# A change to a kernel

A Trainium2 kernel in raw Bass. Each change is traced through the code before it is run; then its result is given, and at the end why.

## The kernel

This version passes the check below. Parts that the changes do not touch are left out, as marked.

~~~python
from contextlib import ExitStack
import numpy as np
import concourse.bass as bass
from concourse import mybir
F32 = mybir.dt.float32
F16 = mybir.dt.float16
ALU = mybir.AluOpType
ACT = mybir.ActivationFunctionType
AX = mybir.AxisListType
N = 2708
D = 256
P = 128
# ... lines 13 to 16 left out
CW = 452
NC = CH * CW
# ... lines 19 to 46 left out
_ROWS = {}
_at = 0
for _name, _n in (("router_b", E0), ("L1_b1", D), ("L1_b2", D), ("L1_b3", D), ("gate_b", E1), ("bg", E1),
                  ("bias", E1), ("gb", E3), ("sb3", D)):
    _ROWS[_name] = (_at, _n)
    _at += _n
NROWS = _at
# ... lines 54 to 61 left out
def build(nc, io):
    ctx = ExitStack()
    with ctx:
        def sb(name, shape, dt=F32):
            return ctx.enter_context(nc.sbuf_tensor(name, shape, dt))
        def sem(name):
# ... lines 68 to 70 left out
        XX = sb("XX", [P, KT * D])
# ... lines 72 to 77 left out
        XH = XX[:, 0:NP].bitcast(F16).rearrange("p (f n) -> p f n", f=FT)
        XL = XX[:, NP:2 * NP].bitcast(F16).rearrange("p (f n) -> p f n", f=FT)
        HAh = R2[:, 0:KT * HS // 2].bitcast(F16).rearrange("p (k d) -> p k d", d=HS)
        HAl = R2[:, KT * HS // 2:KT * (HS + D) // 2].bitcast(F16).rearrange("p (k d) -> p k d", d=D)
        HBh = XX[:, 0:KT * P].bitcast(F16).rearrange("p (k d) -> p k d", d=D)
        HBl = XX[:, KT * P:KT * D].bitcast(F16).rearrange("p (k d) -> p k d", d=D)
# ... lines 84 to 89 left out
        yg2 = BIG[:, YG:YG + 2048].rearrange("p (u a n) -> p u a n", u=4, a=2)
        gbe = BIG[:, YG:YG + 1536].rearrange("p (l w n) -> p l w n", l=3, w=2)
        etmp = BIG[:, YG + 1536:YG + 2048].rearrange("p (u n) -> p u n", u=2)
# ... lines 93 to 99 stand in the diff
        many_f = sb("many_f", [P, 4])
        cnt = sb("cnt", [P, KT])
        bits = sb("bits", [P, 4, 1], U32)
        room = sb("room", [P, 2, 1])
# ... lines 104 to 113 stand in the diff
        lt = sb("lt", [P, P], F16)
        one2 = sb("one2", [P, P], F16)
        ident16 = sb("ident16", [P, P], F16)
# ... lines 117 to 123 stand in the diff
        lane16 = sb("lane16", [P, P], F16)
        tile16 = sb("tile16", [P, JMAX], F16)
        pos1 = sb("pos1", [P, 1])
        which = sb("which", [P, 2 * KT], F16)
# ... lines 128 to 151 left out
        ps = ctx.enter_context(nc.psum_tensor("ps", [P, 8, 512], F32))
# ... lines 153 to 170 left out
        diag = XX[:, 0:14 * P].rearrange("p (q c) -> p q c", c=P)
# ... lines 172 to 195 left out
        class Stage:
            def __init__(self, kind, **totals):
                self.kind, self.base = kind, {}
                for n, total in totals.items():
                    key = (kind, n)
                    if key not in sems:
                        sems[key], counts[key] = sem(f"{kind}_{n}"), 0
# ... lines 203 to 214 left out
        class Own:
            def __init__(self, name):
                self.sem, self.n = sem(name), 0
            def inc(self, op):
                op.then_inc(self.sem, 1)
                self.n += 1
                return self.n
        dv, ac, po = Own("dve_own"), Own("act_own"), Own("pool_own")
# ... lines 223 to 229 left out
            return pe.matmul(out, al, bh, start=False, stop=stop)
        LC = Stage("const", ld=0, v=0, p=0, id=0, x0=0, x1=0, x2=0, x3=0)
        small = [(cols[:, :], "cols"), (rowsf[:, :], "rows"), (b2f[:, :], "b2"), (sel2[:, :], "sel2"),
# ... lines 233 to 239 stand in the diff
            for c, (a, b) in enumerate(XCH):
                sp.dma_start(xT[:, :, 2 * a * P:2 * b * P], io["xT"][:, :, 2 * a * P:2 * b * P]).then_inc(LC[f"x{c}"], 16)
                if c == 0:
# ... lines 243 to 249 stand in the diff
            pool.iota(itmp[:, 256:257], [[1, 1]], base=1, channel_multiplier=1).then_inc(LC["p"], 1)
        def const_first(v):
            v.memset(eps[:, :], LN_EPS).then_inc(LC["v"], 1)
            v.memset(mhalf[:, :], -0.5).then_inc(LC["v"], 1)
            v.memset(HAh[:, :, D:D + 1], 1.0).then_inc(LC["v"], 1)
            v.memset(onesf[:, :], 1.0).then_inc(LC["v"], 1)
# ... lines 256 to 262 stand in the diff
            v.tensor_copy(which[:, :], itmp[:, 0:2 * KT]).then_inc(LC["v"], 1)
# ... lines 264 to 276 stand in the diff
            def __init__(self, src, hi, lo, n, width):
                self.src, self.hi, self.lo, self.n, self.width = src, hi, lo, n, width
                self.base, self.other = wblocks[0], others[0] // 4
                wblocks[0] += n
# ... lines 281 to 283 left out
            def sp(self, sp):
                for b in range(self.n):
# ... lines 286 to 288 left out
                    sp.dma_start(wstage[:, m % 4, 0:self.width], self.src[:, self.at(b)]).then_inc(WS[f"ld{m % 4}"], 16)
            def act(self, act, first=0, last=None):
                for b in range(first, self.n if last is None else last):
                    m = self.base + b
                    act.wait_ge(WS[f"ld{m % 4}"], 16 * (m // 4 - self.other) + 16)
                    act.activation(self.hi[:, self.at(b)], wstage[:, m % 4, 0:self.width], ACT.Copy).then_inc(WS["hi"], 1)
            def pool(self, pool):
                for b in range(self.n):
                    m = self.base + b
                    pool.wait_ge(WS["hi"], m + 1)
                    pool.tensor_tensor(self.lo[:, self.at(b)], wstage[:, m % 4, 0:self.width], self.hi[:, self.at(b)],
                                       ALU.subtract).then_inc(WS["lo"], 1)
        def fsplit(n):
            return BIG[:, 0:n // 2].bitcast(F16), BIG[:, n // 2:n].bitcast(F16)
        class FromMemory:
            def __init__(self, i, hi, lo, n):
                self.i, self.parts, self.n, self.done = i, (hi, lo), n, []
            def sp(self, sp, sem):
                for c in range(4):
                    at = slice(c * self.n // 4, (c + 1) * self.n // 4)
                    for h in range(2):
                        sp.dma_start(self.parts[h][:, at], later[self.i - 1, h, :, at]).then_inc(sem, 16)
# ... lines 311 to 314 left out
        class LaterWeights:
# ... lines 316 to 319 left out
            raw = XX[:, 0:6 * ST].rearrange("p (u n) -> p u n", u=6)
            cut = XX[:, 6 * ST:10 * ST].bitcast(F16).rearrange("p (u h n) -> p u h n", u=4, h=2)
# ... lines 322 to 328 left out
            def raw_weights(self, b):
                return io["f2"][:, self.at(b)] if b < self.N else io["f3"][:, self.at(b - self.N)]
# ... lines 331 to 335 left out
            def load(self, sp, s, g):
                for b in (2 * g, 2 * g + 1):
                    if b >= 6:
                        sp.wait_ge(WS["lo"], self.base + b - 5)
                    sp.dma_start(self.raw[:, b % 6, :], io["f1"][:, self.at(b)]).then_inc(s[self.LD[b % 6]], 16)
# ... lines 341 to 345 left out
            def high(self, act, s, g):
                for b in (2 * g, 2 * g + 1):
                    s.wait(act, self.LD[b % 6], 16 * (b // 6) + 16)
                    s.wait(act, f"w{b % 4}", 16 * (b // 4))
                    act.activation(self.cut[:, b % 4, 0, :], self.raw[:, b % 6, :], ACT.Copy).then_inc(WS["hi"], 1)
            def low(self, pool):
                for b in range(self.N):
                    m = self.base + b
                    pool.wait_ge(WS["hi"], m + 1)
                    pool.tensor_tensor(self.cut[:, b % 4, 1, :], self.raw[:, b % 6, :], self.cut[:, b % 4, 0, :], ALU.subtract)\
# ... lines 356 to 368 left out
        def root_act(act, q, n, s):
            k = ac.inc(act.activation(nrt[:, 5, q:q + n], mvt[:, q:q + n, 1], ACT.Ln, bias=eps[:, 0:1]))
            act.wait_ge(ac.sem, k)
            act.activation(nrt[:, 0, q:q + n], nrt[:, 5, q:q + n], ACT.Exp, scale=-0.5).then_inc(s["le"], 1)
        def root_pool(pool, q, n, s):
            k = po.inc(pool.tensor_scalar(nrt[:, 5, q:q + n], mvt[:, q:q + n, 1], LN_EPS, None, ALU.add))
            pool.wait_ge(po.sem, k)
            pool.tensor_tensor(nrt[:, 0, q:q + n], nrt[:, 5, q:q + n], mhalf[:, 0:n], ALU.pow).then_inc(s["le"], 1)
        def newton(v, q, n, last=True):
            r = nrt[:, 0, q:q + n]
            k = dv.inc(v.scalar_tensor_tensor(nrt[:, 1, q:q + n], mvt[:, q:q + n, 1], LN_EPS, r, ALU.add, ALU.mult))
            v.wait_ge(dv.sem, k)
            k = dv.inc(v.scalar_tensor_tensor(nrt[:, 2, q:q + n], nrt[:, 1, q:q + n], -0.5, r, ALU.mult, ALU.mult))
            v.wait_ge(dv.sem, k)
# ... lines 383 to 385 left out
            v.wait_ge(dv.sem, dv.inc(op))
# ... lines 387 to 390 left out
        def wait_all(v):
            v.wait_ge(dv.sem, dv.n)
# ... lines 393 to 397 left out
        def low_half(v, s, j, b):
            s.wait(v, "xh", j + 1)
            v.tensor_tensor(xtp[:, j % 2, 1, :, :], ps[:, b, :].rearrange("p (q c) -> p q c", q=4), xtp[:, j % 2, 0, :, :],
                            ALU.subtract).then_inc(s["xl"], 1)
        def aggregates(v, s, i, k):
            v.wait_ge(dv.sem, k)
# ... lines 404 to 427 left out
        class S0:
# ... lines 429 to 432 left out
            def pe(self, pe):
                s = self.st
                w = [z[:, 0:4 * D].rearrange("p (s f d) -> p f s d", s=2, f=FT) for z in (WH, WLo)]
                pe.wait_ge(LC["id"], 16)
                def turn_in(j):
                    for c, (a, b) in enumerate(XCH):
                        if j == a:
                            pe.wait_ge(LC[f"x{c}"], 16)
# ... lines 441 to 467 left out
            def act(self, act, beside):
                s = self.st
                act.preload_act_table_set("natural_log_exp_and_others")
                act.wait_ge(LC["v"], 3)
                def rows_in(i):
                    s.wait(act, "tx", i + 1)
                    act.activation(x[:, pair(i), :], bank2(2 + i % 2), ACT.Copy).then_inc(s["xe"], 1)
                rows_in(0)
                for i in range(PR + 4):
# ... lines 477 to 479 left out
                    if 0 <= j < PR:
                        s.wait(act, "mm", j + 1)
                        b = 4 + 2 * (j % 2)
                        act.activation(HAh[:, pair(j), 0:D], ps[:, b:b + 2, D:2 * D], ACT.Copy).then_inc(s["hh"], 1)
# ... lines 484 to 497 left out
            def dve(self, v, beside):
                s = self.st
                const_first(v)
                for i in range(PR + 5):
                    k = None
                    j = i - 5
                    if 0 <= j < PR:
# ... lines 505 to 507 left out
                        v.tensor_tensor(HAl[:, pair(j), :], ps[:, b:b + 2, D:2 * D], HAh[:, pair(j), 0:D], ALU.subtract)\
# ... lines 509 to 521 left out
        class C0:
# ... lines 523 to 537 left out
            def pe(self, pe, beside):
                s = self.st
                after(pe, self.experts, W[1])
                a0, n0 = _ROWS["L1_b1"]
                def linear(j):
                    s.wait(pe, "xl", j + 1)
                    s.wait(pe, "hl", j - 1)
                    for a in range(2):
                        out = ps[:, 4 + j % 2, a * D:(a + 1) * D]
# ... lines 547 to 554 stand in the diff
                        linear(i - 3)
                    if 0 <= i - 1 < PR:
                        turns(pe, s, i - 1, 2 + (i - 1) % 2)
                    if i >= 6:
                        beside.early(pe, i - 6)
            def act(self, act):
                s = self.st
                for i in range(PR + 4):
                    j = i - 4
                    if 0 <= j < PR:
                        s.wait(act, "mm", j + 1)
                        act.activation(nrow[:, pair(j), :], bank2(4 + j % 2), ACT.Copy).then_inc(s["nn"], 1)
# ... lines 567 to 578 left out
            def dve(self, v):
# ... lines 580 to 591 left out
                for i in range(PR + 5):
                    j = i - 5
                    if 0 <= j < PR:
                        s.wait(v, "hh", j + 1)
                        for a in range(2):
                            t = 2 * j + a
                            op = v.scalar_tensor_tensor(HAl[:, t, :], ps[:, 4 + j % 2, a * D:(a + 1) * D], dinv[:, t:t + 1],
                                                        HAh[:, t, 0:D], ALU.mult, ALU.subtract)
# ... lines 600 to 618 left out
        def take_two(v, s, i):
            for t in (2 * i, 2 * i + 1):
                v.wait_ge(s[f"d{t % 4}"], s.at(f"d{t % 4}") + 16 * (t // 4) + 16)
                m = LAST if t == KT - 1 else P
                k = dv.inc(v.scalar_tensor_tensor(x[0:m, t, :], yg2[0:m, t % 4, 0, :], sm[0:m, 0, t, :], x[0:m, t, :],
                                                  ALU.mult, ALU.add))
            v.wait_ge(dv.sem, k)
# ... lines 626 to 630 left out
        class C1:
            GR = -(-PR // 2)
# ... lines 633 to 686 left out
            def act(self, act, filter):
# ... lines 688 to 690 left out
                for i in range(PR + 9):
                    j = i - 8
                    if 0 <= j < PR:
                        s.wait(act, "mm", j + 1)
                        act.activation(HAh[:, pair(j), 0:D], bank2(6 + j % 2), ACT.Copy).then_inc(s["hh"], 1)
# ... lines 696 to 704 left out
                    if 0 <= j < PR and (j % 2 == 1 or j == PR - 1):
# ... lines 706 to 715 left out
                        act.activation(self.h2[:, g % 2, 0, :, 0:n, :], self.th[:, :, 0:n * P].rearrange("p m (t c) -> p m t c", c=P),
                                       ACT.Copy).then_inc(s["h2h"], 1)
# ... lines 718 to 723 left out
            def dve(self, v, filter):
                s = self.st
                after(v, *self.before)
                for i in range(PR + 10):
# ... lines 728 to 751 left out
                    if 0 <= j < PR and (j % 2 == 1 or j == PR - 1):
# ... lines 753 to 755 left out
                        v.tensor_tensor(self.h2[:, g % 2, 1, :, 0:n, :], self.th[:, :, 0:n * P].rearrange("p m (t c) -> p m t c", c=P),
                                        self.h2[:, g % 2, 0, :, 0:n, :], ALU.subtract).then_inc(s["h2l"], 1)
                    if i == PR + 2:
                        filter.square(v, 0)
        class C2:
# ... lines 761 to 817 left out
            def columns(self, dst, j):
                return dst[:, :, 2 * j * P:2 * (j + 1) * P].rearrange("p f (a c) -> p a f c", a=2)
            def tile(self, b):
                return ps[:, b, :].rearrange("p (a f c) -> p a f c", a=2, f=FT)
            def act(self, act):
                s = self.st
                after(act, self.experts)
                for i in range(PR + 4):
                    j = i - 4
                    if 0 <= j < PR:
                        s.wait(act, "mm", j + 1)
                        act.activation(x[:, pair(j), :], bank2(4 + j % 2), ACT.Copy).then_inc(s["hh"], 1)
                    k = {6: (0,), 7: (1, 2), 8: (3,), 9: (4, 5), 10: (6,), 11: (7,)}.get(i, ())
                    for z in k:
                        c, h = self.SPREAD[z]
                        s.wait(act, "fm", z + 1)
                        act.activation(GAT.first(h)[:, c * CW:(c + 1) * CW], ps[:, 7, 0:CW], ACT.Copy, scale=-0.8)\
                           .then_inc(s["nn"], 1)
                    j = i - 2
                    if 0 <= j < PR:
                        s.wait(act, "tx", j + 1)
                        act.activation(self.columns(xT, j), self.tile(j % 2), ACT.Copy).then_inc(s["xe"], 1)
                        s.wait(act, "t", j + 1)
                        act.activation(self.columns(XH, j), self.tile(2 + j % 2), ACT.Copy).then_inc(s["xh"], 1)
# ... lines 842 to 846 left out
            def dve(self, v):
                s = self.st
                after(v, self.experts)
                for i in range(PR + 3):
# ... lines 851 to 853 left out
                    if 0 <= j < PR:
                        s.wait(v, "xh", j + 1)
                        v.tensor_tensor(self.columns(XL, j), self.tile(2 + j % 2), self.columns(XH, j), ALU.subtract)\
# ... lines 857 to 871 left out
        class Rows:
# ... lines 873 to 891 left out
                             start=f == 0, stop=f == FT - 1)
                mm.then_inc(s["lg"], 1)
            def bias(self, pe, s):
# ... lines 895 to 902 stand in the diff
                dv.inc(v.tensor_copy(gbias[:, 0:self.E], ps[:, 7, PR * self.E:(PR + 1) * self.E]))
            def high(self, act, s, t, turned):
                s.wait(act, "rs", t + 1)
# ... lines 906 to 911 left out
                act.activation(row[:, t % 3, 0:D], yln[:, t % 4, :], ACT.Copy).then_inc(s["rh"], 1)
            def low(self, v, s, t):
                s.wait(v, "rh", t + 1)
                v.tensor_tensor(row[:, t % 3, D:2 * D], yln[:, t % 4, :], row[:, t % 3, 0:D], ALU.subtract).then_inc(s["rl"], 1)
            def away(self, act, s, t, turned):
                s.wait(act, "t", turned + t + 1)
                s.wait(act, "lg", t - 3)
                act.activation(xt[:, t % 4, :, :].rearrange("p q c -> p (q c)"), ps[:, 2 + t % 2, 0:D].bitcast(F16), ACT.Copy)\
                   .then_inc(s["xv"], 1)
                act.dma_start(xrows[t * P:(t + 1) * P, :], row[:, t % 3, :]).then_inc(s[f"sr{t % 3}"], 16)
        def statistics(v, s, t, q):
            k = stats(v, x[:, t, :], q)
            v.wait_ge(dv.sem, k)
# ... lines 925 to 929 left out
        class P0:
            def __init__(self, flow):
                self.rows = Rows(E0, 4 * D, ["router_b"])
                self.st = Stage("seq", **{f"d{4 + u}": 16 * len(range(u, KT, 3)) for u in range(3)},
                                **{f"w{u}": 16 * len(range(u, KT, 4)) for u in range(4)},
                                hi=KT, lo=KT, used=KT, ev=KT, ag=KT, le=KT, t=KT, zp=1, **Rows.totals())
# ... lines 936 to 938 left out
                self.freed = [self.st.end(n) for n in ("used", "w0", "w1", "w2", "w3")]
            def pool(self, pool):
                zero_tail(pool, self.st)
            def load(self, sp, t):
                s = self.st
                dst = aslot(4 + t % 3)
                cols = min(P, NC - t * P)
                src = io["adjT"].rearrange("(k p) i -> p k i", p=P)[:, :, t * P:t * P + cols]
                sp.dma_start(dst[:, :, 0:cols], src).then_inc(s[f"d{4 + t % 3}"], 16)
# ... lines 948 to 954 left out
            def pe(self, pe):
                s, rows = self.st, self.rows
                for t in range(KT):
# ... lines 958 to 971 left out
                    mm.then_inc(s["used"], 1)
# ... lines 973 to 975 left out
            def early_high(self, act, t, h):
                self.st.wait(act, f"d{4 + t % 3}", 16 * (t // 3) + 16)
                ks = slice(h * KT // 2, (h + 1) * KT // 2)
                op = act.activation(pslot(t % 4)[:, 0, ks], aslot(4 + t % 3)[:, ks], ACT.Copy)
# ... lines 980 to 988 left out
            def act(self, act):
                s, rows = self.st, self.rows
                def split(t):
# ... lines 992 to 994 left out
                    if t >= 4:
                        s.wait(act, "used", t - 3)
                        s.wait(act, f"w{t % 4}", 16 * (t // 4))
                    act.activation(pslot(t % 4)[:, 0], aslot(4 + t % 3), ACT.Copy).then_inc(s["hi"], 1)
# ... lines 999 to 1007 left out
            def dve(self, v):
                s, rows = self.st, self.rows
                def split(t):
                    s.wait(v, "hi", t + 1)
                    v.tensor_tensor(pslot(t % 4)[:, 1], aslot(4 + t % 3), pslot(t % 4)[:, 0], ALU.subtract).then_inc(s["lo"], 1)
                def take(t):
                    acc = ps[:, t % 2, :]
                    s.wait(v, "used", t + 1)
                    v.tensor_copy(degs[:, t:t + 1], acc[:, D:D + 1])
                    k = dv.inc(v.tensor_scalar(rdt[:, 0, t % 4:t % 4 + 1], acc[:, D:D + 1], 1.0, None, ALU.add))
                    v.wait_ge(dv.sem, k)
                    k = dv.inc(v.reciprocal(rdt[:, 1, t % 4:t % 4 + 1], rdt[:, 0, t % 4:t % 4 + 1]))
                    v.wait_ge(dv.sem, k)
# ... lines 1021 to 1037 left out
        class P1:
            def __init__(self, flow, free, kept):
                self.rows = Rows(E1, 6 * D, ["gate_b"])
                T3 = 3 * KT
                self.st = Stage("seq", **{f"d{u}": 16 * T3 // 6 for u in range(6)}, d6=16 * KT, cb=KT,
                                used=T3, e1=T3, ev=T3, ag=T3 + KT, le=T3 + KT, ny=2 * KT, xh=2 * KT, xl=2 * KT, sq=2 * KT, mm=2 * KT,
                                hh=2 * KT, hl=2 * KT, t=T3, **LATER.totals(), dg=14, gm=4, gb=4, **Rows.totals())
# ... lines 1045 to 1048 left out
                self.freed = [self.st.end(n) for n in ("used", "rl", "cb", "w0", "w1", "w2", "w3")]
                self.counted = [self.st.end("cb")]
            def sp(self, sp):
                s = self.st
                after(sp, self.free, self.kept)
                for n in range(3 * KT + 3):
                    if n < 6:
                        self.flow.st.wait(sp, "ta", (2, 4, 6, 8, 9, 10)[n])
                    s.wait(sp, "used", n - 5)
# ... lines 1058 to 1064 left out
                    if n == 2 or n % 3 == 2 and n > 5:
                        c = max(n - 5, 0) // 3
                        s.wait(sp, "cb", c)
                        sp.dma_start(BIG[:, 6 * SLOT:7 * SLOT], io["adj"][c * P:(c + 1) * P, :]).then_inc(s["d6"], 16)
            def early(self, pe, j):
# ... lines 1070 to 1074 left out
                for n in range(2):
                    for k in (2 * j, 2 * j + 1):
                        mm = three(pe, ps[:, n, :], pslot(n), k, h, l, D, k == 0, k == KT - 1)
                    if j == PR - 1:
                        mm.then_inc(s["used"], 1)
            def pe(self, pe):
# ... lines 1081 to 1098 left out
                def linear(m):
                    s.wait(pe, "sq", m + 1)
                    s.wait(pe, "hl", m - 1)
                    out = ps[:, 4 + m % 2, 0:D]
                    for f in range(FT):
# ... lines 1104 to 1111 stand in the diff
                for n in range(2, T3):
                    p, t = n // KT, n % KT
                    s.wait(pe, f"d{n % 6}", 16 * (n // 6) + 16)
# ... lines 1115 to 1143 left out
                    mm.then_inc(s["used"], 1)
# ... lines 1145 to 1147 left out
            def act(self, act):
                s, rows = self.st, self.rows
                def raw(m):
                    s.wait(act, "used", m + 1)
# ... lines 1152 to 1158 left out
                def high(m):
                    s.wait(act, "ny", m + 1)
                    s.wait(act, "t", m - 2)
                    act.activation(row[:, m % 3, 0:D], nrow[:, m % KT, :], ACT.Copy).then_inc(s["xh"], 1)
                def turned(m):
                    s.wait(act, "t", m + 1)
                    s.wait(act, "mm", m - 3)
                    act.activation(xt[:, m % 4, :, :].rearrange("p q c -> p (q c)"), ps[:, 2 + m % 2, 0:D].bitcast(F16), ACT.Copy)\
                       .then_inc(s["sq"], 1)
                for i in range(3):
# ... lines 1169 to 1175 stand in the diff
                    if m % KT and m > 2:
                        right(m - 1)
                    s.wait(act, "ag", m + 1)
# ... lines 1179 to 1202 left out
            def dve(self, v):
# ... lines 1204 to 1206 left out
                for c in [n for two in names for n in two] + ["b_gcn"]:
                    for f in range(FT):
                        a = _COLS[c] + f
# ... lines 1210 to 1216 stand in the diff
                    v.tensor_tensor(nrow[:, t, :], nrow[:, t, :], etmp[:, m % 2, :], ALU.add).then_inc(s["ev"], 1)
                    s.wait(v, "ev", m + 1)
                def right(m):
                    t, (h, l) = m % KT, self.H[m // KT + 1]
                    s.wait(v, "hh", m + 1)
                    v.scalar_tensor_tensor(l[:, t, :], ps[:, 4 + m % 2, 0:D], dinv[:, t:t + 1], h[:, t, 0:D], ALU.mult, ALU.subtract)\
                     .then_inc(s["hl"], 1)
                def norm(m, q):
                    t, i = m % KT, m // KT
                    k = dv.inc(v.scalar_tensor_tensor(yln[:, t % 4, :], nrow[:, t, :], mvt[:, q, 0:1], gbe[:, i, 0, :],
                                                      ALU.subtract, ALU.mult))
                    v.wait_ge(dv.sem, k)
# ... lines 1229 to 1234 left out
                for m in range(2 * KT):
# ... lines 1236 to 1239 left out
                    v.wait_ge(dv.sem, k)
# ... lines 1241 to 1244 left out
                    v.wait_ge(dv.sem, dv.inc(newton(v, q, 1, last=False)))
# ... lines 1246 to 1248 left out
                    v.tensor_tensor(row[:, m % 3, D:2 * D], nrow[:, t, :], row[:, m % 3, 0:D], ALU.subtract).then_inc(s["xl"], 1)
# ... lines 1250 to 1255 left out
                for t in range(KT + 1):
                    m, q = 2 * KT + t, 4 + t % 4
                    if t < KT:
                        add(m)
                        k = stats(v, nrow[:, t, :], q)
                        v.wait_ge(dv.sem, k)
# ... lines 1262 to 1265 left out
                    if t < KT:
                        s.wait(v, "le", 2 * KT + 2 * t + 1)
                        v.wait_ge(dv.sem, dv.inc(newton(v, q, 1, last=False)))
                        v.wait_ge(dv.sem, dv.inc(norm(m, q)))
                        v.wait_ge(dv.sem, dv.inc(v.tensor_tensor(x[:, t, :], x[:, t, :], nrow[:, t, :], ALU.add)))
# ... lines 1271 to 1277 left out
        class P2:
            def __init__(self, flow, free, top):
                self.rows = Rows(E1, 4 * D, ["bg", "bias"])
                self.st = Stage("seq", **{f"d{4 + u}": 16 * len(range(u, KT, 3)) for u in range(3)}, r=KT, nn=KT, zp=1,
                                hi=KT, lo=KT, used=KT, ev=KT, ag=KT, le=KT, t=KT, **Rows.totals())
# ... lines 1283 to 1285 left out
                self.freed = [self.st.end("used")]
            def sp(self, sp):
# ... lines 1288 to 1297 left out
                with sp.Else():
                    loads(io["adjT"])
            def pe(self, pe):
                s, rows = self.st, self.rows
                for t in range(KT):
# ... lines 1303 to 1306 left out
                    for k in range(KT):
                        if t == 0 and k % 2 == 0:
                            self.flow.st.wait(pe, "hl", k // 2 + 1)
                        if t == 3 and k == 2:
                            rows.bias(pe, s)
                        if t >= 3 and k == 6:
                            rows.turn(pe, s, t - 3, 0)
# ... lines 1314 to 1321 stand in the diff
            def pool(self, pool):
                s = self.st
                for t in range(KT + 1):
                    if t >= 1:
# ... lines 1326 to 1333 left out
            def first_part(self, act, t):
                s = self.st
                s.wait(act, "nn", t + 1)
                s.wait(act, "used", t - 3)
                act.activation(pslot(t % 4)[:, 0], aslot(4 + t % 3), ACT.Copy).then_inc(s["hi"], 1)
# ... lines 1339 to 1358 left out
            def dve(self, v):
                s, rows = self.st, self.rows
                def split(t):
                    s.wait(v, "hi", t + 1)
                    v.tensor_tensor(pslot(t % 4)[:, 1], aslot(4 + t % 3), pslot(t % 4)[:, 0], ALU.subtract).then_inc(s["lo"], 1)
# ... lines 1364 to 1368 left out
                for t in range(KT + 2):
                    if 1 <= t <= KT:
                        s.wait(v, "used", t)
# ... lines 1372 to 1386 left out
        class Route:
# ... lines 1388 to 1399 left out
            def sp(self, sp):
# ... lines 1401 to 1406 left out
                if self.A == 1:
                    sp.dma_start(selE, io["selE"]).then_inc(self.st["sel"], 16)
                else:
                    b2 = io["b2"][0:self.E, self.i * D:(self.i + 1) * D].rearrange("(o e) d -> o e d", o=1)
                    sp.dma_start(b2rows.rearrange("p (e d) -> p e d", d=D), b2.to_broadcast([P, self.E, D])).then_inc(self.st["sel"], 16)
# ... lines 1412 to 1460 left out
            def dve(self, v):
                s, E, A, J = self.st, self.E, self.A, self.J
                shape = [P, KT, E]
                def link(op):
                    v.wait_ge(dv.sem, dv.inc(op))
# ... lines 1466 to 1582 left out
        class Degrees:
# ... lines 1584 to 1586 left out
            def pool(self, pool):
                self.st.wait(pool, "d", 1)
                pool.tensor_tensor(dinv[:, :], degs[:, :], mhalf[:, 0:1].to_broadcast([P, KT]), ALU.pow).then_inc(self.st["r"], 1)
            def dve(self, v):
# ... lines 1591 to 1594 left out
                v.wait_ge(dv.sem, dv.inc(v.tensor_tensor(dtmp[:, 0, :], degs[:, :], dinv[:, :], ALU.mult)))
                k = dv.inc(v.scalar_tensor_tensor(dtmp[:, 1, :], dtmp[:, 0, :], -0.5, dinv[:, :], ALU.mult, ALU.mult))
                v.wait_ge(dv.sem, k)
                v.scalar_tensor_tensor(dinv[:, :], dtmp[:, 1, :], 1.5, dinv[:, :], ALU.add, ALU.mult).then_inc(s["ok"], 1)
        class Many:
# ... lines 1600 to 1611 left out
            def answer(self, v):
                s = self.st
                s.wait(v, "ar", 1)
                v.wait_ge(dv.sem, dv.inc(v.tensor_scalar(many_f[:, 2:3], many_f[:, 1:2], float(TOPK_ROWS), None, ALU.is_gt)))
                v.tensor_copy(many[:, :], many_f[0:1, 2:3]).then_inc(s["ok"], 1)
        def with_bias(v, s, e, out, both, done):
            k = dv.inc(v.tensor_tensor(out, both[:, 0:D], b2rows[:, dyn(e * D, D)], ALU.add))
            v.wait_ge(dv.sem, k)
# ... lines 1620 to 1627 left out
        class Experts0:
# ... lines 1629 to 1703 left out
            def act(self, act):
# ... lines 1705 to 1712 left out
                def hidden(j):
# ... lines 1714 to 1721 left out
                    act.activation(hh[:, u, 0:1, :], hact[:, u, 0:1, :], ACT.Copy).then_inc(s["hi"], 1)
# ... lines 1723 to 1732 left out
            def dve(self, v):
                s, J = self.st, self.J
                def low(j):
                    u = j % 2
                    s.wait(v, "hi", j + 1)
                    v.tensor_tensor(hl[:, u, 0:1, :], hact[:, u, 0:1, :], hh[:, u, 0:1, :], ALU.subtract).then_inc(s["lo"], 1)
# ... lines 1739 to 1748 left out
        class Experts:
# ... lines 1750 to 1779 left out
            def weights_high(self, act, b):
# ... lines 1781 to 1783 left out
                act.activation(LATER.cut[:, b % 4, 0, :], LATER.raw[:, b % 4, :], ACT.Copy).then_inc(s["rh"], 1)
# ... lines 1785 to 1863 left out
            def act(self, act):
# ... lines 1865 to 1872 left out
                def hidden(q):
# ... lines 1874 to 1883 left out
                    act.activation(hh2[:, u, :, :], hact2[:, u, :, :], ACT.Copy).then_inc(s["hi"], 1)
# ... lines 1885 to 1894 left out
            def dve(self, v, between=None):
# ... lines 1896 to 1899 left out
                def low(q):
                    u = q % 2
                    s.wait(v, "hi", q + 1)
                    v.tensor_tensor(hl2[:, u, :, :], hact2[:, u, :, :], hh2[:, u, :, :], ALU.subtract).then_inc(s["lo"], 1)
# ... lines 1904 to 1919 left out
        class TopRows:
# ... lines 1921 to 1930 left out
            def sp(self, sp):
                s = self.st
                with self.branch(sp):
                    with sp.Fori(0, KT) as t:
                        sp.dma_start(self.A, io["adj"][dyn(t * P, P), :]).then_inc(s["ld"], 16)
# ... lines 1936 to 1957 left out
            def dve(self, v):
# ... lines 1959 to 1962 left out
                with self.branch(v), v.Fori(0, KT) as t:
# ... lines 1964 to 1970 left out
                    v.wait_ge(s["ld"], 16 * t + 16)
# ... lines 1972 to 2008 left out
        class GAT:
# ... lines 2010 to 2023 left out
            scored = sem("scored")
# ... lines 2025 to 2034 left out
            def early_sp(self, sp, route):
                after(sp, route)
                sp.dma_start(R2[:, 0:512].rearrange("p (i d) -> p i d", i=2), io["al"]).then_inc(self.st["al"], 16)
            def scores(self, v):
# ... lines 2039 to 2062 left out
                for f in range(FT):
                    k = dv.inc(v.tensor_copy(self.reph[:, f, :, :], every[:, f, 0].to_broadcast(wide)))
                    v.wait_ge(dv.sem, k)
# ... lines 2066 to 2080 left out
            def steps(self, eng, x, body, after_step={}, first={}, near_end=None):
                n0 = KT * x
# ... lines 2083 to 2099 left out
            def pe(self, pe, near_end):
# ... lines 2101 to 2111 left out
                for x in range(3):
                    def body(n, k, u, turn):
# ... lines 2114 to 2130 left out
                        mm.then_inc(s["used"], 1)
                    self.steps(pe, x, body, first={1: turn_scores}, near_end=near_end)
            def release(self, act, x):
                s = self.st
                act.wait_ge(s["used"], KT * (x + 1))
# ... lines 2136 to 2139 left out
                for p in range(2):
                    act.activation(self.NUM[:, p, :].rearrange("p (c n) -> p c n", c=2), ps[:, 2 * p:2 * p + 2, 0:CW],
                                   ACT.Copy).then_inc(s["ev"], 1)
# ... lines 2143 to 2148 left out
            def spread(self, act, x, heads=range(HEADS)):
                s = self.st
                act.wait_ge(s["nt"], 2 * x + 2)
                for h in heads:
                    src, dst = self.halves(h)
                    for d in dst:
                        act.activation(self.IB[d, h // 2, :], self.INV[src], ACT.Copy).then_inc(s["sp"], 1)
            def act(self, act):
# ... lines 2157 to 2173 left out
                def body(n, k, u, turn):
                    if not (isinstance(n, int) and n < 2):
                        act.wait_ge(s["used"], n - 1)
# ... lines 2177 to 2179 left out
                    act.activation(self.G[:, u, 4 * HF:].rearrange("p (h c) -> p h c", h=HEADS),
                                   zp[:, dyn(HEADS * k, HEADS)].rearrange("p (h o) -> p h o", o=1).to_broadcast([P, HEADS, 32]),
                                   ACT.Copy).then_inc(s["gg"], 1)
# ... lines 2183 to 2185 left out
            def pool(self, pool):
# ... lines 2187 to 2189 left out
                def spread(x):
                    cols = slice(x * THIRD, (x + 1) * THIRD)
                    for i, tile in enumerate(self.Qb(x)):
                        q = q_dram[2 * i:2 * i + 2, cols].rearrange("(o h) n -> o h n", o=1)
                        pool.dma_start(tile, q.to_broadcast([P, 2, THIRD])).then_inc(s[f"q{x}"], 16)
# ... lines 2195 to 2200 left out
                pool.wait_ge(s["used"], 3 * KT)
                for z in (cwh, cwl):
                    pool.memset(z, 0.0).then_inc(s["pad"], 1)
            def take(self, v, x):
                s = self.st
                v.wait_ge(s["used"], KT * (x + 1))
                v.tensor_scalar(self.DEN.rearrange("p (c n) -> p c n", c=2), ps[:, 4:6, 0:CW], 1e-37, None, ALU.max)\
                 .then_inc(s["den"], 1)
            def refine(self, v, x):
# ... lines 2210 to 2213 left out
                v.scalar_tensor_tensor(self.INV, self.DEN, 2.0, self.INV, ALU.subtract, ALU.mult).then_inc(s["nt"], 1)
# ... lines 2215 to 2237 left out
            def dve(self, v):
# ... lines 2239 to 2263 left out
                link(v.tensor_tensor(er3, er3, M, ALU.subtract))
# ... lines 2265 to 2270 left out
                def body(n, k, u, turn, x):
                    v.wait_ge(s[f"a{u}"], turn * 16 + 16)
                    if not (isinstance(n, int) and n < 2):
                        v.wait_ge(s["used"], n - 1)
# ... lines 2275 to 2291 left out
        class Tail:
            GT = CW // 4
            GR = 8
# ... lines 2295 to 2308 left out
            def __init__(self, gat):
                self.ln = Stage("seq", mean=CH, d=CH, sq=CH, var=CH, sd=2 * CH, rs=CH, nt=2 * CH, y=CH, hi=CH, lo=CH, d4=32)
                self.gate = Stage("seq", lg=CH, t=CH, xv=3, cw=3, fm=3, a=12, tr=CH, rh=CH, rl=CH, gb=1, gm=1)
# ... lines 2312 to 2316 left out
            def sp(self, sp):
                n, s, out = self.ln, self.st, sem("out_done")
# ... lines 2319 to 2321 left out
                for c in range(CH):
                    s.wait(sp, "ev", c + 1)
                    sp.dma_start(io["out"][:, :, chunk(c)], xT[:, :, chunk(c)]).then_inc(out, 16)
# ... lines 2325 to 2331 left out
            def mean(self, pe, c):
# ... lines 2333 to 2337 left out
                    n.wait(pe, "d", c)
                    g.wait(pe, "rl", c // 2 * 2)
                for f in range(FT):
                    mm = pe.matmul(ps[:, self.spots(c)[0], 0:CW], meanf, xT[:, f, chunk(c)], start=f == 0, stop=f == FT - 1)
# ... lines 2342 to 2349 stand in the diff
            def var(self, pe, c):
                n = self.ln
                n.wait(pe, "sq", c + 1)
                if c > 1:
# ... lines 2354 to 2360 left out
            def pe(self, pe):
# ... lines 2362 to 2419 left out
                for c in range(CH):
# ... lines 2421 to 2436 left out
                    mm.then_inc(s["bc"], 1)
                    s.wait(pe, "ev", c)
                    for f in range(FT):
# ... lines 2440 to 2447 stand in the diff
                        first_layer(c + 1)
                    s.wait(pe, "lo", c * 9 + 9)
                    for f in range(FT):
# ... lines 2451 to 2453 left out
            def act(self, act):
# ... lines 2455 to 2467 left out
                def high(c):
                    n.wait(act, "y", c + 1)
                    act.activation(XH[:, :, chunk(c)], self.d_[:, c % 2, :, :], ACT.Copy).then_inc(n["hi"], 1)
# ... lines 2471 to 2475 left out
                def gate_high(x):
                    act.wait_ge(self.gat.st["pad"], 3)
                    for c in (2 * x, 2 * x + 1):
                        g.wait(act, "tr", c + 1)
                        act.activation(cwh[0:self.E, chunk(c)], ps[0:self.E, 5 - c % 2, 0:CW], ACT.Copy).then_inc(g["rh"], 1)
# ... lines 2481 to 2486 left out
                act.activation(self.gbias, ps[0:self.E, 6, CW:CW + 1], ACT.Copy).then_inc(g["gb"], 1)
# ... lines 2488 to 2494 left out
                g.wait(act, "gb", 1)
                spread = [(0, 7), (0, 8), (1, 0), (1, 1)]
                for c in range(CH):
                    even, more = c % 2 == 0, c // 2 + 1 < CH // 2
                    for i in range(9):
# ... lines 2500 to 2511 left out
                        act.activation(self.hi[:, i, :], src, ACT.Copy).then_inc(s["hi"], 1)
# ... lines 2513 to 2538 left out
            def dve(self, v):
                n, g, s, gat, E, GT, GR = self.ln, self.gate, self.st, self.gat, self.E, self.GT, self.GR
                shape = [GT, GR, E]
                def link(op):
                    v.wait_ge(dv.sem, dv.inc(op))
# ... lines 2544 to 2551 left out
                def scale(c):
# ... lines 2553 to 2557 left out
                    v.scalar_tensor_tensor(self.sd_[:, u, :], self.r2_[:, u, :], 3.0, self.sd_[:, u, :],
                                           ALU.subtract, ALU.mult).then_inc(n["nt"], 1)
# ... lines 2560 to 2563 left out
                def low(c):
                    n.wait(v, "hi", c + 1)
                    v.tensor_tensor(XL[:, :, chunk(c)], self.d_[:, c % 2, :, :], XH[:, :, chunk(c)], ALU.subtract).then_inc(n["lo"], 1)
                def gates(x):
# ... lines 2568 to 2582 left out
                    v.tensor_tensor(M, L, bc(m1), ALU.subtract).then_inc(g["a"], 1)
# ... lines 2584 to 2590 left out
                    v.tensor_tensor(ex, m2, m1, ALU.subtract).then_inc(g["a"], 1)
# ... lines 2592 to 2598 left out
                def gate_low(x):
                    for c in (2 * x, 2 * x + 1):
                        g.wait(v, "rh", c + 1)
                        v.tensor_tensor(cwl[0:E, chunk(c)], ps[0:E, 5 - c % 2, 0:CW], cwh[0:E, chunk(c)], ALU.subtract).then_inc(g["rl"], 1)
# ... lines 2603 to 2615 left out
                for c in range(CH):
                    even, more = c % 2 == 0, c // 2 + 1 < CH // 2
                    for i in range(9):
# ... lines 2619 to 2625 left out
                        v.tensor_tensor(self.lo[:, i, :], src, self.hi[:, i, :], ALU.subtract).then_inc(s["lo"], 1)
# ... lines 2627 to 2786 left out
    for n, E, H in ((0, E0, H0), (1, E1, H1), (2, E1, H1)):
# ... lines 2788 to 2827 left out
def kernel(**inputs):
# ... lines 2829 to 2832 left out
    io = {k[3:]: nc.dram_tensor(k, v.shape, mybir.dt.from_np(v.dtype), kind="ExternalInput").ap()
          for k, v in arrays.items()}
    io["out"] = nc.dram_tensor("out_xT", (P, FT, NC), F32, kind="ExternalOutput").ap()
# ... lines 2836 to 2839 left out
~~~

## The check

Each version is built for the chip and then run in the instruction-level simulator with its race detector on. The run must end, and the outputs must be finite and agree with the reference within bounds. A version can fail by a data race, a semaphore race, a deadlock, NaN or inf, wrong values, a read of memory that it has not written, or a refusal by the build. The simulator fills memory that was never written with NaN and refuses most reads of bytes that still belong to an earlier tile.

## Change 1, to the kernel above

~~~diff
--- before.py
+++ after.py
@@ -93,7 +93,7 @@
         gv = BIG[:, YG + 512:YG + 512 + 5 * KT * HEADS].rearrange("p (i n) -> p i n", i=5)
         selE = BIG[:, 16384:16384 + E0 * P // 2].bitcast(F16)
         b2rows = BIG[:, 16384:16384 + E1 * D]
-        rowsf = XX[0:1, 0:NROWS]
+        rowsf = XX[0:2, 0:NROWS]
         b2f = XX[:, NROWS:NROWS + 4 * D]
         itmp = XX[:, NROWS + 4 * D:NROWS + 4 * D + 512].bitcast(I32)
         many = sb("many", [1, 1], I32)
@@ -104,10 +104,11 @@
         WH = sb("WH", [P, WL], F16)
         WLo = sb("WLo", [P, WL], F16)
         cols = sb("cols", [P, NCOLS])
-        rowh = sb("rowh", [1, NROWS], F16)
-        rowl = sb("rowl", [1, NROWS], F16)
-        bgh = sb("bgh", [1, D], F16)
-        bgl = sb("bgl", [1, D], F16)
+        rowp = sb("rowp", [2, NROWS], F16)
+        rowl = XX[0:2, NROWS + 4 * D + 512:NROWS + 4 * D + 512 + NROWS // 2].bitcast(F16)
+        bgp = sb("bgp", [2, D], F16)
+        bgl = sb("bgl", [2, D], F16)
+        pick = sb("pick", [2, 2])
         b2h = sb("b2h", [P, 4, D], F16)
         b2l = sb("b2l", [P, 4, D], F16)
         sel2 = sb("sel2", [P, 2 * P], F16)
@@ -117,7 +118,7 @@
         iota = sb("iota", [1, JMAX])
         ident = sb("ident", [P, P])
         onesf = sb("onesf", [P, P])
-        ones16 = sb("ones16", [1, 512], F16)
+        ones16 = sb("ones16", [2, 512], F16)
         rev = sb("rev", [P, E0])
         eps = sb("eps", [P, 1])
         mhalf = sb("mhalf", [P, 2])
@@ -233,7 +234,7 @@
                  (lt[:, :], "lt"), (one2[:, :], "one2"), (ident16[:, :], "ident16"),
                  (iota[:, :], "iota"), (rev[:, :], "rev"), (ones16[:, :], "ones16")]
         XCH = [(0, 3), (3, 6), (6, 9), (9, 11)]
-        CONST_DVE = 17
+        CONST_DVE = 21
         LC.done = [(LC["ld"], 16 * len(small)), (LC["v"], CONST_DVE)]
         def first_loads(sp):
             sp.dma_start(ident[:, :], io["ident"]).then_inc(LC["id"], 16)
@@ -243,7 +244,8 @@
                     W[0].sp(sp)
         def const_loads(sp):
             for dst, name in small:
-                sp.dma_start(dst, io[name]).then_inc(LC["ld"], 16)
+                src = io[name].to_broadcast([2, io[name].shape[1]]) if name in ("rows", "ones16") else io[name]
+                sp.dma_start(dst, src).then_inc(LC["ld"], 16)
         def const_pool(pool):
             pool.iota(itmp[:, 0:P], [[1, P]], base=0, channel_multiplier=0).then_inc(LC["p"], 1)
             pool.iota(itmp[:, 128:128 + JMAX], [[P, JMAX]], base=DUMP + 1, channel_multiplier=1).then_inc(LC["p"], 1)
@@ -256,7 +258,7 @@
         def const_dve(v):
             v.wait_ge(LC["ld"], 16 * len(small))
             v.wait_ge(LC["p"], 3)
-            v.tensor_copy(rowh[:, :], rowsf[:, :]).then_inc(LC["v"], 1)
+            v.tensor_copy(rowp[:, :], rowsf[:, :]).then_inc(LC["v"], 1)
             v.tensor_copy(b2h[:, :, :].rearrange("p a b -> p (a b)"), b2f[:, :]).then_inc(LC["v"], 1)
             v.tensor_copy(lane16[:, :], itmp[:, 0:P]).then_inc(LC["v"], 1)
             v.tensor_copy(tile16[:, :], itmp[:, 0:JMAX]).then_inc(LC["v"], 1)
@@ -264,13 +266,19 @@
             v.tensor_copy(dump[:, :], itmp[:, 128:128 + JMAX]).then_inc(LC["v"], 1)
             v.tensor_copy(pos1[:, :], itmp[:, 256:257]).then_inc(LC["v"], 1)
             v.wait_ge(LC["v"], 11)
-            v.tensor_tensor(rowl[:, :], rowsf[:, :], rowh[:, :], ALU.subtract).then_inc(LC["v"], 1)
+            v.tensor_tensor(rowl, rowsf[:, :], rowp[:, :], ALU.subtract).then_inc(LC["v"], 1)
             v.tensor_tensor(b2l[:, :, :].rearrange("p a b -> p (a b)"), b2f[:, :],
                             b2h[:, :, :].rearrange("p a b -> p (a b)"), ALU.subtract).then_inc(LC["v"], 1)
             v.tensor_scalar(padm[:, :], pos1[:, :], float(LAST), None, ALU.is_le).then_inc(LC["v"], 1)
             v.tensor_scalar(padbig[:, :], pos1[:, :], float(LAST), 16384.0, ALU.is_gt, ALU.mult).then_inc(LC["v"], 1)
             v.memset(cnt[:, :], 0.0).then_inc(LC["v"], 1)
             v.memset(dtmp[:, :, :], 0.0).then_inc(LC["v"], 1)
+            v.tensor_scalar(pick[:, 0:1], pos1[0:2, :], -1.0, 2.0, ALU.mult, ALU.add).then_inc(LC["v"], 1)
+            v.tensor_scalar(pick[:, 1:2], pos1[0:2, :], 1.0, None, ALU.subtract).then_inc(LC["v"], 1)
+            v.wait_ge(LC["v"], CONST_DVE - 2)
+            v.tensor_scalar(rowl, rowl, pick[:, 1:2], None, ALU.mult).then_inc(LC["v"], 1)
+            v.wait_ge(LC["v"], CONST_DVE - 1)
+            v.scalar_tensor_tensor(rowp[:, :], rowp[:, :], pick[:, 0:1], rowl, ALU.mult, ALU.add).then_inc(LC["v"], 1)
         WS = Stage("w", ld0=0, ld1=0, ld2=0, ld3=0, hi=0, lo=0)
         wblocks, others = [0], [0]
         class Weights:
@@ -547,8 +555,7 @@
                         for f in range(FT):
                             mm3(pe, out, xtp[:, j % 2, 0, 2 * a + f, :], xtp[:, j % 2, 1, 2 * a + f, :],
                                 WH[:, f * D:(f + 1) * D], WLo[:, f * D:(f + 1) * D], start=f == 0)
-                        pe.matmul(out, ones16[:, 0:P], rowh[:, a0:a0 + n0], start=False, stop=False)
-                        mm = pe.matmul(out, ones16[:, 0:P], rowl[:, a0:a0 + n0], start=False, stop=True)
+                        mm = pe.matmul(out, ones16[:, 0:P], rowp[:, a0:a0 + n0], start=False, stop=True)
                     mm.then_inc(s["mm"], 1)
                 for i in range(PR + 3):
                     if 0 <= i - 3 < PR:
@@ -895,8 +902,7 @@
                 for i, r in enumerate(self.rows):
                     a, n = _ROWS[r]
                     out = ps[:, 7, PR * n:(PR + 1) * n]
-                    pe.matmul(out, ones16[:, 0:P], rowh[:, a:a + n], start=i == 0, stop=False)
-                    mm = pe.matmul(out, ones16[:, 0:P], rowl[:, a:a + n], start=False, stop=i == len(self.rows) - 1)
+                    mm = pe.matmul(out, ones16[:, 0:P], rowp[:, a:a + n], start=i == 0, stop=i == len(self.rows) - 1)
                 mm.then_inc(s["pz"], 1)
             def bias_out(self, v, s):
                 s.wait(v, "pz", 1)
@@ -1104,8 +1110,7 @@
                         w = 2 * D * (m // KT + 1) + f * D
                         mm3(pe, out, xt[:, m % 4, f, :], xt[:, m % 4, 2 + f, :], WH[:, w:w + D], WLo[:, w:w + D], start=f == 0)
                     a, n = _ROWS[f"L1_b{m // KT + 2}"]
-                    pe.matmul(out, ones16[:, 0:P], rowh[:, a:a + n], start=False, stop=False)
-                    pe.matmul(out, ones16[:, 0:P], rowl[:, a:a + n], start=False, stop=True).then_inc(s["mm"], 1)
+                    pe.matmul(out, ones16[:, 0:P], rowp[:, a:a + n], start=False, stop=True).then_inc(s["mm"], 1)
                 for j in range(self.flow.BESIDE, PR):
                     self.early(pe, j)
                 vectors()
@@ -1169,7 +1174,7 @@
                     s.wait(act, "gm", i + 1)
                     act.activation(gbe[:, i, :, :].rearrange("p w n -> p (w n)"), ps[:, 5 + i, :], ACT.Copy).then_inc(s["gb"], 1)
                 s.wait(act, "gm", 4)
-                act.activation(bgh[:, :], ps[0:1, 4, 0:D], ACT.Copy).then_inc(s["gb"], 1)
+                act.activation(bgp[:, :], ps[0:2, 4, 0:D], ACT.Copy).then_inc(s["gb"], 1)
                 for n in range(1, 2 * KT + 1):
                     m = n - 1
                     raw(m)
@@ -1210,7 +1215,9 @@
                         v.tensor_scalar(diag[:, q, :], ident[:, :], cols[:, a:a + 1], None, ALU.mult).then_inc(s["dg"], 1)
                         q += 1
                 s.wait(v, "gb", 4)
-                dv.inc(v.tensor_tensor(bgl[:, :], ps[0:1, 4, 0:D], bgh[:, :], ALU.subtract))
+                v.wait_ge(dv.sem, dv.inc(v.tensor_tensor(bgl[:, :], ps[0:2, 4, 0:D], bgp[:, :], ALU.subtract)))
+                v.wait_ge(dv.sem, dv.inc(v.tensor_scalar(bgl[:, :], bgl[:, :], pick[:, 1:2], None, ALU.mult)))
+                dv.inc(v.scalar_tensor_tensor(bgp[:, :], bgp[:, :], pick[:, 0:1], bgl[:, :], ALU.mult, ALU.add))
                 def add(m):
                     t = m % KT
                     s.wait(v, "e1", m + 1)
@@ -1314,8 +1321,7 @@
                         if t >= 3 and k == 14:
                             rows.logits(pe, s, t - 3)
                         three(pe, out, pr, k, HAh, HAl, D, k == 0, False)
-                    pe.matmul(out[:, 0:D], ones16[:, 0:P], bgh[:, :], start=False, stop=False)
-                    pe.matmul(out[:, 0:D], ones16[:, 0:P], bgl[:, :], start=False, stop=True).then_inc(s["used"], 1)
+                    pe.matmul(out[:, 0:D], ones16[:, 0:P], bgp[:, :], start=False, stop=True).then_inc(s["used"], 1)
                 for t in range(KT - 3, KT):
                     rows.turn(pe, s, t, 0)
                     rows.logits(pe, s, t)
@@ -2342,8 +2348,7 @@
                 mm.then_inc(n["mean"], 1)
             def means(self, pe):
                 a, w = _ROWS["gb"]
-                pe.matmul(ps[0:self.E, 6, CW:CW + 1], rowh[:, a:a + w], ones16[:, 0:1], start=True, stop=False)
-                pe.matmul(ps[0:self.E, 6, CW:CW + 1], rowl[:, a:a + w], ones16[:, 0:1], start=False, stop=True)\
+                pe.matmul(ps[0:self.E, 6, CW:CW + 1], rowp[:, a:a + w], ones16[:, 0:1], start=True, stop=True)\
                   .then_inc(self.gate["gm"], 1)
                 for c in range(2):
                     self.mean(pe, c)
@@ -2440,8 +2445,7 @@
                         out, fs = ps[:, 6 + f, 0:CW], slice(f * P, (f + 1) * P)
                         mm3(pe, out, b2h[:, 3, fs], b2l[:, 3, fs], cwh[:, chunk(c)], cwl[:, chunk(c)], start=True)
                         a = _ROWS["sb3"][0] + f * P
-                        pe.matmul(out, rowh[:, a:a + P], ones16[:, 0:CW], start=False, stop=False)
-                        pe.matmul(out, rowl[:, a:a + P], ones16[:, 0:CW], start=False, stop=False)
+                        pe.matmul(out, rowp[:, a:a + P], ones16[:, 0:CW], start=False, stop=False)
                     if even and more:
                         mean(c + 2)
                     if c + 1 < CH:
~~~

### Trace

1. Hunks in order.
 - Views: `rowsf` grows to `XX[0:2, 0:NROWS]`.
 - Tensors: `rowh`/`rowl` [1, NROWS] give way to `rowp` [2, NROWS]. `rowl` becomes a view of XX from word NROWS + 4 * D + 512. `bgh` becomes `bgp`, and `bgp` and `bgl` have two partitions. `pick` [2, 2] F32 is new.
 - `ones16` becomes [2, 512].
 - `CONST_DVE` goes from 17 to 21.
 - `const_loads`: "rows" and "ones16" are broadcast to two partitions.
 - `const_dve`: the copy targets `rowp`; two picks, one scaling and one merge are added on LC["v"].
 - C0 `linear`, `Rows` bias, P1 `linear`, P2, Tail `means` and the Tail output: two K=1 matmuls become one K=2 matmul (banks 4/5, 7, 4/5, `out`, 6, 6/7).
 - P1 act and dve: `bgp` is taken from `ps[0:2, 4, 0:D]`, with two further DVE ops on dv.sem.

2. Does the count on LC["v"] still close? `const_first` prints four memsets: 1 to 4. The copies `rowp`, `b2h`, `lane16`, `tile16`, `which`, `dump`, `pos1` give 5 to 11, which agrees with `v.wait_ge(LC["v"], 11)`. Then `rowl` 12, `b2l` 13, `padm` 14, `padbig` 15, `cnt` 16, `dtmp` 17. The picks make 18 and 19, and the wait is for 21 - 2 = 19. The scaling makes 20, the wait is for 20, and the merge makes 21. Each wait equals the whole number issued before it, so only full completion meets it. `LC.done` takes 21 from the same name.

3. Are same-engine reads ordered? The Trainium skill's Vector engine page says that the DRAIN does not protect a read after a write. `pick` reads `pos1` (11) behind the wait for 11. The in-place `rowl` op reads `rowl` (12) and `pick` (19) behind the wait for 19. The merge reads the scaled `rowl` behind the wait for 20. All dependent pairs have a wait between them.

4. Values. The iota has base 1 and channel multiplier 1, so `pos1` is 1 on partition 0 and 2 on partition 1. `pick[:, 0]` = -pos1 + 2 = 1, 0. `pick[:, 1]` = pos1 - 1 = 0, 1. Partition 0 of `rowp` becomes high * 1 + 0, partition 1 becomes 0 + low. Both products are exact in fp32 and the fp16 results are representable. A K=2 product with ones gives high + low, the sum that the two removed matmuls gave.

5. Is partition 1 ever NaN, which a zero factor would not remove? `rowsf` row 1 is filled by the broadcast DMA, and the copy waits for `16 * len(small)`. `ones16` row 1 is filled likewise. The source repeats with step 0, which a DMA source may do. `to_broadcast([2, n])` on an AP with a leading 1 has the same form as the `b2.to_broadcast([P, self.E, D])` load. The number of DMAs stays `len(small)`.

6. Does `rowl` fit in XX, and does it touch neighbours? KT = 22, so XX has 5632 words. NROWS is 4 * 256 = 1024 plus E0 + 3 * E1 + E3. `itmp` ends at NROWS + 1536, and `rowl` begins exactly there, with NROWS // 2 words. For expert counts summing to some dozens, it ends near word 3200. An odd NROWS would leave the view one element short; the values of E0, E1, E3 are left out. Where `wstage` lives is also left out, so an overlap there cannot be tested. Nothing printed places an early tensor in those words.

7. Later users of XX: `HBh`, `HBl`, `diag`, `LATER.raw` and `XH` cover these words. `rowl` is read only inside `const_dve`, whose last increment is counted in `LC.done`; all former late readers are matmuls that now read the separate tensor `rowp`. Some of the later writers' own wait lines are left out, but a writer behind `LC.done` is behind the merge too.

8. C0 `linear`: `lhsT` `ones16[:, 0:P]` is [2, 128], `rhs` is [2, 256]; both start at partition 0. `start=False` adds onto the `mm3` group in the bank, and `stop=True` ends it. The semaphore is on this last matmul. P1 `linear` is the same.

9. Bias rows in bank 7. With one name, i = 0 has start and stop both true. For P2's `["bg", "bias"]`, the first starts, the second stops, and both have width E1, so they share the columns. `pz` rises once after the loop.

10. `bgp`. ACT copies rows 0 and 1 of bank 4 to fp16 and makes gb 4. DVE waits for gb 4, subtracts, waits, scales by `pick[:, 1:2]`, waits, and merges. Is row 1 of bank 4 written? The matmul of `vectors()` is left out. The same gm group supplies `ps[:, 5 + i, :]` on all partitions for `gbe`, from `diag` built in the one loop that includes "b_gcn", so an all-ones stationary with 128 columns is the natural reading. It is not proved by a printed line.

11. Who holds back P2's read of `bgp`? The final merge has no direct wait, but it raises dv.n, and later `v.wait_ge(dv.sem, k)` lines in `norm` and behind the `stats` calls wait for higher counts before publishing P1's results. The former final writer, `bgl`, stood in the same place. Bank 4 is read only by the subtract, which is now waited for at once; the two added ops touch SBUF alone.

12. Tail: `rowp[:, a:a + w]` is [2, E] against `ones16[:, 0:1]`, start and stop true, output [E, 1]. The output matmul is [2, 128] by [2, 452], and 452 fp32 fit a bank. It keeps `start=False, stop=False` after `mm3` with `start=True`.

13. Legality and space. The picks are F32 [2, 1] scalars at partition 0, with operands in the same quadrant. Each DVE op has at most one PSUM input. `rowp` costs the bytes of `rowh`, the `rowl` allocation goes, and `pick` adds 8 bytes. Whether left-out lines pair `ones16[:, ...]` with a one-partition operand is not visible; every printed use was converted.

14. Weighing. No printed line gives a fault. The riskiest new access is the read of `ps[0:2, 4, 0:D]`, supported only indirectly by the full-partition `gbe` reads; next comes the new place of `rowl` in XX, closed for its own accesses by the waits for 19 and 20. The forecast is that the version passes, with the remaining doubt in the left-out lines.

Verdict before the run: it passes the check (chance of passing: 77 in 100).

### Result

The version passed the check.

## Why change 1 passed

A near version failed with a data race:

~~~text
RaceCondition: Single-core race (core 0)
READ(XX) without proper synchronization with prior op WRITE(XX) which is DVE instruction #141, but this READ is only synchronized with DVE instructions through #140.
Prior Instruction I-8830 : DVE TensorTensor wait:S[const_v]>=11 out=[dt.float16@XX_set+2168:[[11264, 2], [1, 1084]]] in=[dt.float32@XX_set:[[5632, 2], [1, 1084]], dt.float16@rowp_set:[[1084, 2], [1, 1084]]] op=AluOpType.subtract  update:S[const_v]++1
Current Instruction I-8831 : DVE TensorTensor out=[dt.float16@b2l_set:[[1024, 128], [1, 1024]]] in=[dt.float32@XX_set+1084:[[5632, 128], [1, 1024]], dt.float16@b2h_set:[[1024, 128], [1, 1024]]] op=AluOpType.subtract  update:S[const_v]++1
~~~

From that version to this one:

~~~diff
--- before.py
+++ after.py
@@ -106,5 +106,5 @@
         cols = sb("cols", [P, NCOLS])
         rowp = sb("rowp", [2, NROWS], F16)
-        rowl = XX[0:2, NROWS:NROWS + NROWS // 2].bitcast(F16)
+        rowl = XX[0:2, NROWS + 4 * D + 512:NROWS + 4 * D + 512 + NROWS // 2].bitcast(F16)
         bgp = sb("bgp", [2, D], F16)
         bgl = sb("bgl", [2, D], F16)
~~~

The likeliest break was the new home of `rowl` inside XX, which also holds live constants. `b2f = XX[:, NROWS:NROWS + 4 * D]` and `itmp`, the next 512 words, are still read in `const_dve`.

The message gives NROWS = 1084. The passing line starts `rowl` at `NROWS + 4 * D + 512` = 2620 and ends it at 3162, past `rowsf` (0 to 1084), `b2f` (1084 to 2108) and `itmp` (2108 to 2620), inside the 5632-word row.

The near version started it at `NROWS`. The message shows I-8830 writing fp16 offset 2168, which is word 1084, on two partitions. I-8831, the `b2l` subtract, reads `XX_set+1084` over 1024 words. Words 1084 to 1625 overlap, with no wait between the two DVE instructions. The Trainium skill's Vector engine page says that DRAIN does not make such a same-engine read safe. A wait alone would only order the overwrite: `b2l` would then subtract from `rowl`'s bits on partitions 0 and 1 (not run). The address, not the later waits for 19 and 20, keeps `b2f` intact.

On a chip. No chip run of this version is shown, and a pass in the simulator leaves that open.

The trace in hindsight. The forecast was right. Step 6 decided it by placing `rowl` exactly at the end of `itmp`, though it never named `b2f`, the buffer at risk. Step 14 says the place in XX is "closed for its own accesses by the waits for 19 and 20"; those waits order `rowl`'s own chain, while the start at word 2620 protects `b2f`. Step 7 is false where it lists `diag` among views that "cover these words": `diag` ends at 14 * 128 = 1792, below 2620. Step 11 is false in "Bank 4 is read only by the subtract": ACT's copy into `bgp` reads it too. NROWS = 1084 settles the odd-length doubt. Steps 6, 7, 10 and 13 rested partly on left-out lines; the pass shows no fault there in the simulator.

To carry over. When a separate tensor becomes a view of a shared buffer, list the word range of every view still to be read there and check that the new range misses them all, including reads by the next instruction on the same engine.
